# A change to a kernel

A Trainium2 kernel in Tile for eight cores. Each change is traced through the code before it is run; then its result is given, and at the end why.

## The reference

~~~python
import numpy as np
import jax
import jax.numpy as jnp
def _softmax(x, axis=-1):
    return jax.nn.softmax(x, axis=axis)
def _gelu(x):
    return jax.nn.gelu(x, approximate=True)
def _silu(x):
    return jax.nn.silu(x)
def _sigmoid(x):
    return jax.nn.sigmoid(x)
def _layernorm(x, axis=-1, eps=1e-05):
    m = jnp.mean(x, axis=axis, keepdims=True)
    v = jnp.var(x, axis=axis, keepdims=True)
    return (x - m) / jnp.sqrt(v + eps)
def _scatter_add(tgt, idx, src, axis=0):
    return tgt.at[idx].add(src)
def _segment_sum(src, seg, n):
    return jax.ops.segment_sum(src, seg, n)
kernel_name = 'mk_seq_preln_d1_jaxref_r8_ea6a46'
def setup_float32(seed: int=0):
    np.random.seed(seed)
    _w = jnp.asarray
    def _L0_attn_setup():
        import jax, jax.numpy as jnp
        import numpy as np
        NQ, NKV, HD, SW = (32, 8, 64, 64)
        QM = NQ // NKV
        def _rope_tables(L):
            inv_freq = (1.0 / 1024.0) ** jnp.linspace(0.0, 1.0, HD // 4)
            inv_freq = jnp.concatenate([inv_freq, jnp.zeros(HD // 4)])
            theta = jnp.arange(L, dtype=jnp.float32)[:, None] * inv_freq[None, :]
            return (jnp.cos(theta), jnp.sin(theta))
        def _apply_rope(x, cos, sin):
            x1, x2 = jnp.split(x, 2, axis=-1)
            return jnp.concatenate([x1 * cos + x2 * sin, -x1 * sin + x2 * cos], axis=-1)
        key = jax.random.key(0)
        k1, k2, k3 = jax.random.split(key, 3)
        B, L, D = (1, 256, 256)
        x = jax.random.normal(k1, (B, L, D), jnp.float32)
        W_qkv = jax.random.normal(k2, (D, (NQ + 2 * NKV) * HD), jnp.float32) * 0.02
        W_out = jax.random.normal(k3, (NQ * HD, D), jnp.float32) * 0.02
        s = jnp.zeros((1, NKV, QM), jnp.float32)
        return {'x': x, 'W_qkv': W_qkv, 'W_out': W_out, 's': s}
    _L0_attn_in = _L0_attn_setup()
    def _L0_ffn_setup():
        import math
        import jax, jax.numpy as jnp
        import numpy as np
        NUM_EXPERTS = 8
        TOP_K = 2
        CAP_FACTOR = 1.25
        D_MODEL = 256
        D_HIDDEN = 1024
        B, S = (4, 256)
        key = jax.random.key(0)
        ks = jax.random.split(key, 6)
        x = jax.random.normal(ks[0], (B, S, D_MODEL), dtype=jnp.float32)
        gating_w = jax.random.normal(ks[1], (D_MODEL, NUM_EXPERTS), dtype=jnp.float32) * (1.0 / math.sqrt(D_MODEL))
        w1 = jax.random.normal(ks[2], (NUM_EXPERTS, D_MODEL, D_HIDDEN), dtype=jnp.float32) * (1.0 / math.sqrt(D_MODEL))
        b1 = jnp.zeros((NUM_EXPERTS, D_HIDDEN), dtype=jnp.float32)
        w2 = jax.random.normal(ks[3], (NUM_EXPERTS, D_HIDDEN, D_MODEL), dtype=jnp.float32) * (1.0 / math.sqrt(D_HIDDEN))
        b2 = jnp.zeros((NUM_EXPERTS, D_MODEL), dtype=jnp.float32)
        return {'x': x, 'gating_w': gating_w, 'w1': w1, 'b1': b1, 'w2': w2, 'b2': b2}
    _L0_ffn_in = _L0_ffn_setup()
    _d = {'L0_attn_x': _L0_attn_in['x'], 'L0_attn_W_qkv': _L0_attn_in['W_qkv'], 'L0_attn_W_out': _L0_attn_in['W_out'], 'L0_attn_s': _L0_attn_in['s'], 'L0_ffn_gating_w': _L0_ffn_in['gating_w'], 'L0_ffn_w1': _L0_ffn_in['w1'], 'L0_ffn_b1': _L0_ffn_in['b1'], 'L0_ffn_w2': _L0_ffn_in['w2'], 'L0_ffn_b2': _L0_ffn_in['b2']}
    _x0 = _d['L0_attn_x']
    _d['L0_attn_x'] = jax.random.normal(jax.random.fold_in(jax.random.key(0), 1), (4, 512, 256), dtype=_x0.dtype)
    del _x0
    return _d
def reference_float32(L0_attn_x, L0_attn_W_qkv, L0_attn_W_out, L0_attn_s, L0_ffn_gating_w, L0_ffn_w1, L0_ffn_b1, L0_ffn_w2, L0_ffn_b2):
    def _L0_attn_ref(x, W_qkv, W_out, s):
        import jax, jax.numpy as jnp
        import numpy as np
        NQ, NKV, HD, SW = (32, 8, 64, 64)
        QM = NQ // NKV
        def _rope_tables(L):
            inv_freq = (1.0 / 1024.0) ** jnp.linspace(0.0, 1.0, HD // 4)
            inv_freq = jnp.concatenate([inv_freq, jnp.zeros(HD // 4)])
            theta = jnp.arange(L, dtype=jnp.float32)[:, None] * inv_freq[None, :]
            return (jnp.cos(theta), jnp.sin(theta))
        def _apply_rope(x, cos, sin):
            x1, x2 = jnp.split(x, 2, axis=-1)
            return jnp.concatenate([x1 * cos + x2 * sin, -x1 * sin + x2 * cos], axis=-1)
        B, L, D = x.shape
        proj = x @ W_qkv
        q, k, v = jnp.split(proj, (NQ * HD, (NQ + NKV) * HD), axis=-1)
        cos, sin = _rope_tables(L)
        q = _apply_rope(q.reshape(B, L, NKV, QM, HD), cos[None, :, None, None, :], sin[None, :, None, None, :])
        k = _apply_rope(k.reshape(B, L, NKV, HD), cos[None, :, None, :], sin[None, :, None, :])
        v = v.reshape(B, L, NKV, HD)
        sm_scale = 1.0 / jnp.sqrt(jnp.float32(HD))
        attn = jnp.einsum('bqhmd,bkhd->bhmqk', q, k) * sm_scale
        q_pos = jnp.arange(L)[:, None]
        k_pos = jnp.arange(L)[None, :]
        mask = (q_pos >= k_pos) & (q_pos < k_pos + SW)
        attn = jnp.where(mask, -jnp.inf, attn)
        sink = jnp.broadcast_to(s[:, :, :, None, None], attn.shape[:-1] + (1,))
        w = jax.nn.softmax(jnp.concatenate([attn, sink], axis=-1), axis=-1)[..., :-1]
        out = jnp.einsum('bhmqk,bkhd->bqhmd', w, v).reshape(B, L, NQ * HD)
        return out @ W_out
    def _L0_ffn_ref(x, gating_w, w1, b1, w2, b2):
        import math
        import jax, jax.numpy as jnp
        import numpy as np
        NUM_EXPERTS = 8
        TOP_K = 2
        CAP_FACTOR = 1.25
        D_MODEL = 256
        D_HIDDEN = 1024
        B, S = (4, 256)
        b, s, d = x.shape
        x_flat = x.reshape(-1, d)
        T = x_flat.shape[0]
        num_items = T * TOP_K
        capacity = int(math.ceil(num_items / NUM_EXPERTS * CAP_FACTOR))
        gates = jax.nn.softmax(x_flat @ gating_w, axis=-1)
        topk_w, topk_idx = jax.lax.top_k(gates, TOP_K)
        norm_w = topk_w / (jnp.sum(topk_w, axis=-1, keepdims=True) + 1e-08)
        flat_e = topk_idx.reshape(-1)
        flat_t = jnp.repeat(jnp.arange(T, dtype=jnp.int32), TOP_K)
        flat_w = norm_w.reshape(-1)
        onehot = (flat_e[:, None] == jnp.arange(NUM_EXPERTS)[None, :]).astype(jnp.int32)
        pos_all = jnp.cumsum(onehot, axis=0) - 1
        position = jnp.take_along_axis(pos_all, flat_e[:, None].astype(jnp.int32), axis=1)[:, 0]
        valid = position < capacity
        pos_scatter = jnp.where(valid, position, capacity)
        buf = jnp.zeros((NUM_EXPERTS, capacity, d), dtype=x.dtype)
        buf = buf.at[flat_e, pos_scatter].set(x_flat[flat_t], mode='drop')
        h = jnp.maximum(jnp.einsum('ecd,edh->ech', buf, w1) + b1[:, None, :], 0.0)
        out_e = jnp.einsum('ech,ehd->ecd', h, w2) + b2[:, None, :]
        pos_gather = jnp.minimum(position, capacity - 1)
        gathered = out_e[flat_e, pos_gather]
        w_eff = jnp.where(valid, flat_w, 0.0)
        out_flat = jnp.zeros_like(x_flat).at[flat_t].add(gathered * w_eff[:, None])
        return out_flat.reshape(b, s, d)
    x = L0_attn_x
    x = x + _L0_attn_ref(_layernorm(x, axis=-1), L0_attn_W_qkv, L0_attn_W_out, L0_attn_s)
    x = x + _L0_ffn_ref(_layernorm(x, axis=-1), L0_ffn_gating_w, L0_ffn_w1, L0_ffn_b1, L0_ffn_w2, L0_ffn_b2)
    return x
_drawn_inputs = setup_float32
def setup_float32(seed=0):
    import zlib
    import numpy as np
    out = dict(_drawn_inputs(seed))
    spreads = {'L0_attn_s': (0.0, 0.1), 'L0_ffn_b1': (0.0, 0.1), 'L0_ffn_b2': (0.0, 0.1)}
    factors = {}
    for name, (base, spread) in spreads.items():
        noise = np.random.default_rng([zlib.crc32(name.encode()), seed]).standard_normal(out[name].shape)
        drawn = base * np.exp(spread * noise) if base else spread * noise
        out[name] = jnp.asarray(drawn.astype(out[name].dtype))
    for name, factor in factors.items():
        out[name] = (out[name] * factor).astype(out[name].dtype)
    return out
def setup_inputs():
    return {k: jnp.asarray(v).astype(jnp.bfloat16) for k, v in setup_float32(0).items()}
def reference(**inputs):
    out = reference_float32(**{k: v.astype(jnp.float32) for k, v in inputs.items()})
    return jax.tree.map(lambda v: v.astype(jnp.bfloat16), out)
~~~

## The kernel

This version passes the check below. Parts that the changes do not touch are left out, as marked.

~~~python
from contextlib import ExitStack
import numpy as np
import ml_dtypes
import concourse.tile as tile
import concourse.bass as bass
from concourse import mybir
from concourse.libnrt import PhysicalAddress, get_dma_mask_from_physical, logical_to_physical_core_id
F32 = mybir.dt.float32
BF16 = mybir.dt.bfloat16
I32 = mybir.dt.int32
U32 = mybir.dt.uint32
ALU = mybir.AluOpType
ACT = mybir.ActivationFunctionType
AX = mybir.AxisListType
GROUPS = [list(range(8))]
S = 96
SU = 16
SI = S // SU
# ... lines 19 to 25 stand in the diff
    tri = (p[:, None] < p[None, :]).astype(np.float64)
    ones = np.ones((128, 128))
    trim = tri - 256.0 * ident
    i8 = np.broadcast_to(np.arange(8), (128, 8))
    q = np.arange(256)
    m0 = 1.0 - ((q[None, :] >= p[:, None]) & (q[None, :] < p[:, None] + 64))
    iota = np.broadcast_to(np.repeat(np.arange(S) - 256.0, 8), (128, S * 8))
# ... lines 33 to 45 stand in the diff
        if half == 1:
# ... lines 47 to 54 stand in the diff
    shape = list(a.shape)
    shape[dim] = n
    return a.to_broadcast(shape)
def kernel(tc: tile.TileContext, ins: dict, outs: list) -> None:
    nc = tc.nc
    x_in = ins["L0_attn_x"]
    wqkv, wout, s_in = ins["L0_attn_W_qkv"], ins["L0_attn_W_out"], ins["L0_attn_s"]
    gw, w1, b1, w2, b2 = (ins["L0_ffn_" + n] for n in ("gating_w", "w1", "b1", "w2", "b2"))
    out = outs[0]
    x_flat = x_in.rearrange("b l d -> (b l) d")
    V, A, G, PE = nc.vector, nc.scalar, nc.gpsimd, nc.tensor
    sconst = nc.inline_tensor(_shared_consts(), name="sconst")
    cconst = nc.inline_tensor(_core_consts(), name="cconst")
    with ExitStack() as es:
        const = es.enter_context(tc.tile_pool(name="const", bufs=1))
        big = es.enter_context(tc.tile_pool(name="big", bufs=1))
        work = es.enter_context(tc.tile_pool(name="work", bufs=2))
        small = es.enter_context(tc.tile_pool(name="small", bufs=2))
        PS = bass.MemoryType.PSUM
        ps_o = es.enter_context(tc.tile_pool(name="ps_o", bufs=2, space=PS))
        ps_m = es.enter_context(tc.tile_pool(name="ps_m", bufs=2, space=PS))
# ... lines 76 to 97 stand in the diff
        sink = const.tile([128, 32], BF16, name="sink")
        nc.scalar.dma_start(out=sink[:], in_=s_in.rearrange("o g m -> (o g m)").unsqueeze(0).to_broadcast([128, 32]))
        gwb = const.tile([128, 2, 8], BF16, name="gwb")
        nc.scalar.dma_start(out=gwb[:], in_=gw.rearrange("(k p) e -> p k e", p=128))
        w1s = big.tile([128, 2, 1024], BF16, name="w1s")
        nc.sync.dma_start(out=w1s[:], in_=w1[bass.ds(pid, 1), :, :].rearrange("o (k p) h -> p (o k) h", p=128))
        w2s = big.tile([128, 8, 256], BF16, name="w2s")
        nc.sync.dma_start(out=w2s[:], in_=w2[bass.ds(pid, 1), :, :].rearrange("o (k p) h -> p (o k) h", p=128))
        b1b = const.tile([128, 8], BF16, name="b1b")
        nc.sync.dma_start(out=b1b[:], in_=b1[bass.ds(pid, 1), :].rearrange("o (k p) -> p (o k)", p=128))
        b2b = const.tile([128, 256], BF16, name="b2b")
        nc.sync.dma_start(out=b2b[:], in_=b2[bass.ds(pid, 1), :].to_broadcast([128, 256]))
        iota = const.tile([128, S * 8], BF16, name="iota")
        nc.sync.dma_start(out=iota[:], in_=sconst[:, 648:648 + S * 8])
        epsc = const.tile([128, 1], F32, name="epsc")
        G.memset(epsc[:], 1e-5)
        warm = const.tile([128, 512], BF16, name="warm")
        G.memset(warm[:], 0.0)
        def rstd_of(mv, n, name, r=None):
            ln = small.tile([128, n], F32, name="ln" + name)
            A.activation(ln[:], mv[:, :, 1], ACT.Ln, bias=epsc[:])
            if r is None:
                r = small.tile([128, n], F32, name="rs" + name)
            A.activation(r[:], ln[:], ACT.Exp, scale=-0.5)
            return r
        def stats(src, mv):
            st = small.tile([128, 6], F32, name="bnst", bufs=4)
            V.bn_stats(st[:], src)
# ... lines 126 to 141 stand in the diff
                stats(xt[:, t, :], mv[:, i, :])
            r = rstd_of(mv, len(ts), name)
            xn = [work.tile([128, 256], BF16, name="xn") for t in ts]
# ... lines 145 to 204 stand in the diff
        acc = big.tile([128, 2, 256], F32, name="acc")
        class Av:
            def __init__(self, n, j, mp, P):
                self.n, self.j, self.mp, self.P, self.at = n, j, mp, P, [None, None]
            def av(self, qt):
                j, mp, P = self.j, self.mp, self.P
                o = ps_o.tile([128, 4, 65], F32, name="o", tag="o")
                for g in range(2):
# ... lines 213 to 219 stand in the diff
                                o[:, :, 64].rearrange("p (g m) -> p g m", g=2), es_v, ALU.add)
                rd = small.tile([128, 4], F32, name="rd")
                V.reciprocal(rd[:], den)
                self.at[qt] = at = work.tile([128, 4, 64], BF16, name="at", bufs=4)
                V.tensor_tensor(at[:], o[:, :, 0:64], bc(rd[:], 2, 64), ALU.mult)
            def tr(self, qts=(0, 1), copy=None):
                n = len(qts)
                pa = ps_m.tile([128, 2, n, 128], BF16, name="pa", tag="m")
                for i, qt in enumerate(qts):
                    for g in range(2):
                        PE.transpose(pa[:, g, i, :], self.at[qt][:, 2 * g:2 * g + 2, :].rearrange("p a d -> p (a d)"), ident)
                dst = aT[:].rearrange("p (j g m) q -> p j g m q", j=4, g=2)[:, self.j, :, self.mp, qts[0] * 128:(qts[-1] + 1) * 128]
                (copy or V.tensor_copy)(dst, pa[:].rearrange("p g q c -> p g (q c)"))
        def outproj(blocks, first, qts=(0, 1)):
            y = ps_m.tile([128, 2, 256], F32, name="y", tag="m")
            for qt in qts:
                for i, b in enumerate(blocks):
                    PE.matmul(y[:, qt, :], lhsT=aT[:, b, qt * 128:(qt + 1) * 128], rhs=wo[:, b, :],
                              start=(i == 0), stop=(i == len(blocks) - 1))
            q0, q1 = qts[0], qts[-1] + 1
            V.tensor_tensor(acc[:, q0:q1, :], y[:, q0:q1, :], xt[:, q0:q1, :] if first else acc[:, q0:q1, :], ALU.add)
        its = [(j, mp) for j in range(4) for mp in range(2)]
        blk = lambda j, mp: [4 * j + mp, 4 * j + 2 + mp]
        identf = const.tile([128, 128], F32, name="identf")
        G.tensor_copy(identf[:], ident)
        gwf = const.tile([128, 2, 8], F32, name="gwf")
        G.tensor_copy(gwf[:], gwb[:])
        i8f = const.tile([128, 8], F32, name="i8f")
        G.tensor_copy(i8f[:], i8)
        onesf = const.tile([128, 128], F32, name="onesf")
        G.memset(onesf[:], 1.0 / 256.0)
        b1f = const.tile([128, 8], F32, name="b1f")
        G.tensor_copy(b1f[:], b1b[:])
        gc = const.tile([128, 2, 8], F32, name="gc")
        gc2 = const.tile([128, 2, 2, 8], BF16, name="gc2")
        woT = big.tile([128, 2, 8, 128], BF16, name="woT")
        wg = big.tile([128, 8, 2, 8], BF16, name="wg")
        wgf = big.tile([128, 8, 8], F32, name="wgf")
        def gate_centre():
            pg = ps_m.tile([128, 8], F32, name="pg", tag="m")
            for k in range(2):
                PE.matmul(pg[:], lhsT=onesf[:], rhs=gwf[:, k, :], start=(k == 0), stop=(k == 1))
            V.tensor_tensor(gc[:], gwf[:], bc(pg[:], 1, 2), ALU.subtract)
            V.tensor_copy(gc2[:, :, 0, :], gc[:])
            V.tensor_tensor(gc2[:, :, 1, :], gc[:], gc2[:, :, 0, :], ALU.subtract)
        def wo_transpose(h):
            pw_ = ps_m.tile([128, 2, 4, 128], BF16, name="pw_", tag="m")
            for i in range(4):
                for k in range(2):
                    PE.transpose(pw_[:, k, i, :], wo[:, 8 + 4 * h + i, k * 128:(k + 1) * 128], ident)
            V.tensor_copy(woT[:, :, 4 * h:4 * h + 4, :], pw_[:])
        def gate_wo():
            pwg = ps_m.tile([128, 8, 2, 8], F32, name="pwg", tag="m")
# ... lines 273 to 288 left out
        nb = big.tile([128, 2, 256], BF16, name="nb")
# ... lines 290 to 301 left out
        def x2_logits(dst, t):
            pl = ps_m.tile([128, 8], F32, name="pl", tag="m")
            for k in range(2):
                PE.matmul(pl[:], lhsT=x2T[:, k, t * 128:(t + 1) * 128], rhs=gc[:, k, :], start=(k == 0), stop=(k == 1))
            V.tensor_copy(dst[:, t, :], pl[:])
        def norm2(t):
            V.tensor_scalar(nb[:, t, :], x2[:, t, :], mv2[:, t, 0:1], rstd2[:, t:t + 1], ALU.subtract, ALU.mult)
        def slots(flagged):
            pos = ps_o.tile([128, 2, 8], F32, name="pos", tag="o")
# ... lines 311 to 314 left out
            pc = ps_o.tile([128, 72], F32, name="pc", tag="o")
            for t in range(2):
                PE.matmul(pc[:, 0:8], lhsT=ones, rhs=M[:, t, :], start=(t == 0), stop=(t == 1))
            if flagged:
                PE.matmul(pc[:, 8:72], lhsT=ones, rhs=ok[:], start=True, stop=True)
                with nc.allow_low_precision("a sum of small whole numbers"):
                    V.tensor_reduce(fl[:], pc[:], AX.X, ALU.add)
            A.copy(cnt[:], pc[:, 0:8])
        def build_D(t):
            iov = iota[:].rearrange("p (i u e) -> p i u e", u=SU, e=8)
            V.tensor_tensor(D[t][:], iov, bc(bc(poss[:, t, :], 1, SU), 1, SI), ALU.is_equal)
        def warm_up(n, pool=ps_s, tag="sc"):
# ... lines 327 to 391 stand in the diff
                            V.tensor_copy(ahl[:, 0, :, :], acc[:])
                            V.tensor_tensor(ahl[:, 1, :, :], acc[:], ahl[:, 0, :, :], ALU.subtract)
                    else:
                        if n == 1:
                            gate_centre()
                            wo_transpose(0)
                        if n == 2:
                            wo_transpose(1)
                        if n in (3, 4, 5, 6):
                            jj = (n - 3) // 2
                            outproj(blk(jj, 0) + blk(jj, 1), first=(jj == 0), qts=((n - 3) % 2,))
                avs.append(Av(n, j, mp, P))
            y3 = ps_s.tile([128, 2, 512], F32, name="y3", tag="sc")
            def y3_add(t, blocks, start=False, stop=False):
                for i, b in enumerate(blocks):
                    PE.matmul(y3[:, t, 0:256], lhsT=aT[:, b, t * 128:(t + 1) * 128], rhs=wo[:, b, :],
# ... lines 408 to 412 left out
        with tc.manual_schedule(engines={mybir.EngineType.PE, mybir.EngineType.DVE, mybir.EngineType.Activation}):
            last = avs[7]
            last.av(0)
            last.av(1)
            G.tensor_scalar(okl[:], dv, 1e-20, -1.0, ALU.is_ge, ALU.mult)
            G.tensor_scalar(ok[:], dv, 1e25, None, ALU.is_le)
            G.tensor_tensor(ok[:], ok[:], okl[:], ALU.mult)
            plw = ps_s.tile([128, 2, 512], F32, name="plw", tag="sc")
# ... lines 421 to 457 left out
            warm_up(8)
            safe = nc.values_load(fl[0:1, 0:1], min_val=-8192, max_val=8192,
                                  skip_runtime_bounds_check_because="a sum of 0/1 flags")
        with tc.If(safe > 512 - 8192), tc.tile_pool(name="fb", bufs=1) as fb:
            neg = [fb.tile([128, 512], F32, name="neg%d" % t) for t in range(2)]
            m3p = fb.tile([128, 128], BF16, name="m3p")
            G.memset(m3p[:], 1.0)
            V.tensor_copy(m3p[:, 0:64], m3[:])
            for t in range(2):
                G.memset(neg[t][:], 0.0)
            for t, kt, src in ((0, 0, m0[:, 0:128]), (1, 0, m0[:, 128:256]), (1, 1, m0[:, 0:128]), (0, 3, m3p[:])):
                pm = ps_m.tile([128, 128], BF16, name="pm", tag="m")
                PE.transpose(pm[:], src, ident)
                V.tensor_scalar(neg[t][:, kt * 128:(kt + 1) * 128], pm[:], 1.0, 1e30, ALU.subtract, ALU.mult)
            skv = sink[:].rearrange("p (j g m) -> p j g m", j=4, g=2)
            V.tensor_copy(acc[:], xt[:, 0:2, :])
            kc = fb.tile([128, 512], BF16, name="kc")
            vc = fb.tile([128, 4, 2, 64], BF16, name="vc")
            sj = fb.tile([128, 2, 4], F32, name="sj")
            qj = fb.tile([128, 4, 256], BF16, name="qj")
            woj = fb.tile([128, 4, 256], BF16, name="woj")
            atj = fb.tile([128, 2, 2, 4, 64], BF16, name="atj")
            aTj = fb.tile([128, 4, 256], BF16, name="aTj")
# ... lines 481 to 492 stand in the diff
                    for qt in range(2):
                        for g in range(2):
                            sp = ps_s.tile([128, 512], F32, name="sp", tag="sc")
                            PE.matmul(sp[:], lhsT=qc[g * 64:(g + 1) * 64, qt * 128:(qt + 1) * 128],
                                      rhs=kc[g * 64:(g + 1) * 64, :], start=True, stop=True)
# ... lines 498 to 501 left out
                            sh = sj[:, g, bass.ds(m, 1)]
                            V.scalar_tensor_tensor(ng[:], ng[:], 0.125, sh, ALU.mult, ALU.max)
                            V.tensor_scalar(ng[:], ng[:], -1.0, None, ALU.mult)
                            pf_ = fb.tile([128, 512], BF16, name="pf_", bufs=2)
                            dn_ = fb.tile([128, 2], F32, name="dn_", bufs=2)
                            A.activation(pf_[:], sm[:], ACT.Exp, bias=ng[:], scale=0.125, accum_out=dn_[:, 0:1])
                            A.activation(dn_[:, 1:2], sh, ACT.Exp, bias=ng[:])
# ... lines 509 to 511 left out
                            pp_ = ps_m.tile([128, 4, 128], BF16, name="pp_", tag="m")
                            for kt in range(4):
                                PE.transpose(pp_[:, kt, :], pf_[:, kt * 128:(kt + 1) * 128], ident)
                            pT = fb.tile([128, 4, 128], BF16, name="pT", bufs=2)
                            V.tensor_copy(pT[:], pp_[:])
                            of = ps_o.tile([128, 64], F32, name="of", tag="o")
# ... lines 518 to 569 left out
        rcnt = big.tile([128, 8, 8], F32, name="rcnt")
        with tc.collective(replica_groups=GROUPS, shared_outs=[recv[0][:], recv[1][:], rcnt[:]], sems=3) as cc:
            i1 = cc.remote_dma_broadcast_einops(rcnt[:], cnt[:], remote_sem=cc.sems[2], repeat="R p f -> S p R f")
            i0 = [cc.remote_dma_broadcast_einops(recv[d][:], send[d][:], remote_sem=cc.sems[d],
                                                 rearrange="R P d S F -> S P d R F") for d in range(2)]
            cc.wait_inc(cc.sems[2], i1, acquire=[rcnt[:]])
            for d in range(2):
                cc.wait_inc(cc.sems[d], i0[d], acquire=[recv[d][:]])
        allr = [[big.tile([128, 4, 256], BF16, name="allr%d_%d" % (f, t)) for t in range(2)] for f in range(2)]
        for f in range(2):
            for t in range(2):
                G.memset(allr[f][t][:], 0.0)
        ngm = big.tile([128, 2], F32, name="ngm")
        V.scalar_tensor_tensor(ngm[:], mx[:, :, 0], -1.0, rstd2[:], ALU.mult, ALU.mult)
        ex = big.tile([128, 2, 8], F32, name="ex")
        z = big.tile([128, 2], F32, name="z")
        for t in range(2):
            A.activation(ex[:, t, :], lg[:, t, :], ACT.Exp, bias=ngm[:, t:t + 1], scale=rstd2[:, t:t + 1], accum_out=z[:, t:t + 1])
        V.tensor_tensor(ex[:], ex[:], M[:], ALU.mult)
        dn = big.tile([128, 2], F32, name="dn")
        V.tensor_reduce(dn[:], ex[:], AX.X, ALU.add)
        V.scalar_tensor_tensor(dn[:], z[:], 1e-8, dn[:], ALU.mult, ALU.add)
        V.reciprocal(dn[:], dn[:])
# ... lines 593 to 599 stand in the diff
        V.tensor_tensor(gp[:], poss[:], bc(base[:], 1, 2), ALU.add)
        wv = big.tile([128, 2, 8], BF16, name="wv")
        V.scalar_tensor_tensor(wv[:], gp[:], CAP - 256.0, Wt[:], ALU.is_lt, ALU.mult)
        wx = big.tile([128, 2, 8], F32, name="wx")
        V.scalar_tensor_tensor(wx[:], poss[:], S - 256.0, wv[:], ALU.is_ge, ALU.mult)
        wxn = big.tile([128, 16], BF16, name="wxn")
        V.tensor_scalar(wxn[:], wx[:].rearrange("p t e -> p (t e)"), 0.0, None, ALU.is_gt)
        pk = ps_m.tile([128, 16], F32, name="pk", tag="m")
        PE.matmul(pk[:], lhsT=ones, rhs=wxn[:], start=True, stop=True)
        flo = big.tile([128, 1], I32, name="flo")
        with nc.allow_low_precision("a sum of small whole numbers"):
            V.tensor_reduce(flo[:], pk[:], AX.X, ALU.add)
        over = nc.values_load(flo[0:1, 0:1], min_val=0, max_val=2048,
                              skip_runtime_bounds_check_because="a sum of 2048 flags")
# ... lines 614 to 617 left out
        for t in range(2):
            dw = work.tile([128, SI, 8, SU], BF16, name="Dw")
            G.tensor_tensor(dw[:], D[t][:].rearrange("p i u e -> p i e u"), bc(bc(wv[:, t, :], 1, SI), 3, SU), ALU.mult)
# ... lines 621 to 626 left out
        with tc.manual_schedule(engines=E3):
            for h in range(2):
                for hk in range(8):
# ... lines 630 to 633 left out
                    src = ph[:, 0:4 * S].rearrange("p (r i u) -> p i r u", r=8, u=SU)
# ... lines 635 to 641 left out
                    py = ps_o.tile([128, 256], F32, name="py", tag="o")
# ... lines 643 to 646 left out
        with tc.If(over > 0, preferred_fallthrough_block=False), tc.tile_pool(name="ob", bufs=1) as ob:
# ... lines 648 to 653 left out
            with tc.For_i(0, 8, 1) as e:
# ... lines 655 to 671 left out
                for t in range(2):
                    po_ = ps_o.tile([128, 256], F32, name="po_", tag="o")
# ... lines 674 to 678 left out
                    V.scalar_tensor_tensor(x2[:, t, :], ye[:], wx[:, t, bass.ds(e, 1)], x2[:, t, :], ALU.mult, ALU.add)
        yrecv = [big.tile([128, H, 256], BF16, name="yrecv%d" % h) for h in range(2)]
        with tc.collective(replica_groups=GROUPS, shared_outs=[yrecv[0][:], yrecv[1][:]], sems=2) as cc:
            i0 = [cc.remote_dma_broadcast_einops(yrecv[h][:], ysend[h][:], remote_sem=cc.sems[h],
                                                 rearrange="R (S u) i f -> S (R u) i f", sizes={"u": SU}) for h in range(2)]
            for h in range(2):
                cc.wait_inc(cc.sems[h], i0[h], acquire=[yrecv[h][:]])
        fin = [big.tile([128, 256], BF16, name="fin%d" % t) for t in range(2)]
        with tc.manual_schedule(engines=E3):
            pf = [ps_m.tile([128, 256], F32, name="pf", tag="m") for t in range(2)]
            for h in range(2):
                for t in range(2):
                    for i in range(H):
                        PE.matmul(pf[t][:], lhsT=C[:, h * H + i, t * 128:(t + 1) * 128], rhs=yrecv[h][:, i, :],
                                  start=(h == 0 and i == 0), stop=(h == 1 and i == H - 1))
# ... lines 694 to 715 stand in the diff
~~~

## The check

Each version is built for the chip and then run in the instruction-level simulator with its race detector on. The run must end, and the outputs must be finite and agree with the reference within bounds. A version can fail by a data race, a semaphore race, a deadlock, NaN or inf, wrong values, a read of memory that it has not written, or a refusal by the build. The simulator fills memory that was never written with NaN and refuses most reads of bytes that still belong to an earlier tile. Tile gives a tile its slot at its first write; tiles of one tag take their slots in the order in which the code first writes them, while other ready work may be reordered; a deadlock over slots is found when the kernel is built. The race detector takes semaphore waits and drains, with what follows from them, as order. Queue order serves between TensorE's matmuls and transposes, except in the row-tile case below; on another engine it does not order a compute instruction's write after an earlier compute instruction's read, whatever the distance. It also counts as data races, when nothing orders them, two engines on one PSUM bank and 32-partition quadrant, reads included; two matmuls from different row tiles of one tiling mode into one bank and quadrant; and two Pool instructions in which different Q7 cores both read or both write the same 16 partitions, the cores being counted from each operand's start partition. A wait on an engine's compute instruction covers its earlier compute instructions. Most reads of SBUF or PSUM bytes last written under another tensor's name are refused, padding included.

## Change 1, to the kernel above

~~~diff
--- before.py
+++ after.py
@@ -19,7 +19,7 @@
 CAP = 640.0
 H = SI // 2
 def input_shard_spec():
-    return {"L0_attn_x": (("core_a", "core_b"), None, None)}
+    return {"L0_attn_x": (("core_a", "core_b"), "hbm", None)}
 def _shared_consts():
     p = np.arange(128)
     ident = np.eye(128)
@@ -33,13 +33,12 @@
     return np.concatenate([ident, trim, ones, m0, i8, iota], axis=1).astype(ml_dtypes.bfloat16)
 def _core_consts():
     inv = np.concatenate([(1.0 / 1024.0) ** np.linspace(0.0, 1.0, 16, dtype=np.float32)])
-    out = np.zeros((8, 128, 4 * 64 + 64 + 8), np.float32)
+    out = np.zeros((8, 128, 2 * 64 + 64 + 8), np.float32)
     p = np.arange(128)
     for c in range(8):
         half = c % 2
-        for t in range(4):
-            base = (half * 256 if t < 2 else (1 - half) * 256) + (t % 2) * 128
-            th = (base + p)[:, None].astype(np.float32) * inv[None, :].astype(np.float32)
+        for t in range(2):
+            th = (half * 256 + t * 128 + p)[:, None].astype(np.float32) * inv[None, :].astype(np.float32)
             cos, sin = np.cos(th), np.sin(th)
             out[c, :, t * 64:(t + 1) * 64] = np.concatenate([cos, cos, sin, -sin], axis=1)
         mask = np.ones((128, 64), np.float32)
@@ -47,8 +46,8 @@
             k = 128 + p
             qq = 256 + np.arange(64)
             mask = 1.0 - ((qq[None, :] >= k[:, None]) & (qq[None, :] < k[:, None] + 64))
-        out[c, :, 256:320] = mask
-        out[c, :, 320:328] = (np.arange(8) < c).astype(np.float32)[None, :]
+        out[c, :, 128:192] = mask
+        out[c, :, 192:200] = (np.arange(8) < c).astype(np.float32)[None, :]
     return out
 def bc(ap, dim, n):
     a = ap.unsqueeze(dim)
@@ -76,22 +75,20 @@
         scores = es.enter_context(ExitStack())
         ps_s = scores.enter_context(tc.tile_pool(name="ps_s", bufs=2, space=PS))
         A.preload_act_table_set("natural_log_exp_and_others")
-        pid = nc.sync.partition_id()
-        half = pid % 2
-        xt = big.tile([128, 4, 256], BF16, name="xt")
-        own0 = nc.sync.snap(half * 256)
-        far0 = nc.sync.snap((1 - half) * 256)
-        nc.sync.dma_start(out=xt[:, 0:2, :], in_=x_flat[bass.ds(own0, 256), :].rearrange("(t p) d -> p t d", p=128))
-        nc.sync.dma_start(out=xt[:, 2:4, :], in_=x_flat[bass.ds(far0, 256), :].rearrange("(t p) d -> p t d", p=128))
+        xt = big.tile([128, 2, 256], BF16, name="xt")
+        nc.sync.dma_start(out=xt[:], in_=x_flat.rearrange("(t p) d -> p t d", p=128))
         cst = const.tile([128, 648], BF16, name="cst")
         nc.scalar.dma_start(out=cst[:], in_=sconst[:, 0:648])
         ident, trim, ones, m0 = (cst[:, 0:128], cst[:, 128:256], cst[:, 256:384], cst[:, 384:640])
         i8 = cst[:, 640:648]
-        cc_t = const.tile([128, 328], F32, name="cc_t")
-        nc.sync.dma_start(out=cc_t[:], in_=cconst[bass.ds(pid, 1), :, :].rearrange("o p f -> (o p) f"))
         wq = big.tile([128, 2, 3072], BF16, name="wq")
         wq_src = wqkv.rearrange("(k p) n -> p k n", p=128)
-        for c0, c1 in ((2048, 2560), (0, 512), (2560, 3072), (512, 1280), (1280, 2048)):
+        for c0, c1 in ((2048, 2560), (0, 512)):
+            nc.sync.dma_start(out=wq[:, :, c0:c1], in_=wq_src[:, :, c0:c1])
+        pid = nc.sync.partition_id()
+        cc_t = const.tile([128, 200], F32, name="cc_t")
+        nc.sync.dma_start(out=cc_t[:], in_=cconst[bass.ds(pid, 1), :, :].rearrange("o p f -> (o p) f"))
+        for c0, c1 in ((2560, 3072), (512, 1280), (1280, 2048)):
             nc.sync.dma_start(out=wq[:, :, c0:c1], in_=wq_src[:, :, c0:c1])
         wo = big.tile([128, 16, 256], BF16, name="wo")
         nc.sync.dma_start(out=wo[:], in_=wout.rearrange("(b p) n -> p b n", p=128))
@@ -126,16 +123,19 @@
             V.bn_aggr(mv, st[:])
         qTa = big.tile([128, 4, 4, 256], BF16, name="qTa")
         qT = [qTa[:, j, :, :] for j in range(4)]
-        kT = big.tile([128, 4, 512], BF16, name="kT")
-        vS = [big.tile([128, 8, 65], BF16, name="vS%d" % t) for t in range(4)]
+        kTo, kTf = (big.tile([128, 4, 256], BF16, name="kT" + n) for n in "of")
+        vo, vf = (big.tile([128, 2, 8, 65], BF16, name="v" + n) for n in "of")
         aT = big.tile([128, 16, 256], BF16, name="aT")
-        xnT = big.tile([128, 2, 512], BF16, name="xnT")
-        for t in range(4):
-            G.memset(vS[t][:, :, 64:65], 1.0)
+        xnT = big.tile([128, 2, 256], BF16, name="xnT")
+        G.memset(vo[:, :, :, 64:65], 1.0)
+        def k_tile(kt):
+            return (kTo, kTf)[kt // 2][:, :, (kt % 2) * 128:(kt % 2 + 1) * 128]
+        def v_tile(kt):
+            return (vo, vf)[kt // 2][:, kt % 2, :, :]
         den_all = big.tile([128, 8, 2, 4], F32, name="den_all")
         esink = const.tile([128, 32], F32, name="esink")
         m3 = const.tile([128, 64], BF16, name="m3")
-        cs_v = cc_t[:, 0:256].rearrange("p (t c f j) -> p t c f j", t=4, c=2, f=2)
+        cs_v = cc_t[:, 0:128].rearrange("p (t c f j) -> p t c f j", t=2, c=2, f=2)
         def ln_tiles(ts, name):
             mv = small.tile([128, len(ts), 2], F32, name="mv" + name)
             for i, t in enumerate(ts):
@@ -145,60 +145,66 @@
             for i, t in enumerate(ts):
                 V.tensor_scalar(xn[i][:], xt[:, t, :], mv[:, i, 0:1], r[:, i:i + 1], ALU.subtract, ALU.mult)
             return xn
-        def ln_transpose(ts, xn):
-            for i, t in enumerate(ts):
+        def ln_transpose(xn):
+            for t in range(2):
                 pt = ps_m.tile([128, 2, 128], BF16, name="pt", tag="m")
                 for k in range(2):
-                    PE.transpose(pt[:, k, :], xn[i][:, k * 128:(k + 1) * 128], ident)
-                A.copy(xnT[:, :, t * 128:(t + 1) * 128], pt[:])
-        def project(pp, t, c0, perm=False):
+                    PE.transpose(pt[:, k, :], xn[t][:, k * 128:(k + 1) * 128], ident)
+                (A.copy if t == 0 else V.tensor_copy)(xnT[:, :, t * 128:(t + 1) * 128], pt[:])
+        def project(pp, t, w):
             for k in range(2):
-                w = wq[:, k, c0:c0 + 512]
-                PE.matmul(pp, lhsT=xnT[:, k, t * 128:(t + 1) * 128],
-                          rhs=w.rearrange("p (g m d) -> p m g d", g=2, m=4) if perm else w,
-                          start=(k == 0), stop=(k == 1))
-        def rope(pp, t, nt, pass_eng):
-            r = work.tile([128, nt, 512], BF16, name="roped%d" % nt)
-            t1 = work.tile([128, nt, 8, 2, 16], BF16, name="t1_%d" % nt)
-            t2 = work.tile([128, nt, 8, 2, 16], BF16, name="t2_%d" % nt)
-            v = pp.rearrange("p t (h f r j) -> p t h f r j", h=8, f=2, r=2, j=16)
-            rv = r[:].rearrange("p t (h f r j) -> p t h f r j", h=8, f=2, r=2, j=16)
-            cs, sn = cs_v[:, t:t + nt, 0, :, :], cs_v[:, t:t + nt, 1, :, :]
-            V.tensor_tensor(t1[:], v[:, :, :, :, 0, :], bc(cs, 2, 8), ALU.mult)
+                PE.matmul(pp, lhsT=xnT[:, k, t * 128:(t + 1) * 128], rhs=w(k), start=(k == 0), stop=(k == 1))
+        def q_cols(j, mp):
+            return lambda k: wq[:, k, j * 512:(j + 1) * 512].rearrange("p (g m d) -> p m g d", g=2, m=4)[:, 2 * mp:2 * mp + 2, :, :]
+        def rope(pp, nh, name, pass_eng, evac=None):
+            r = work.tile([128, 2, nh * 64], BF16, name="r" + name)
+            t1 = work.tile([128, 2, nh, 2, 16], BF16, name="t1" + name)
+            t2 = work.tile([128, 2, nh, 2, 16], BF16, name="t2" + name)
+            view = lambda ap: ap.rearrange("p t (h f r j) -> p t h f r j", h=nh, f=2, r=2, j=16)
+            v16 = lambda ap: ap.rearrange("p t (g r j) -> p t g r j", r=2, j=16)
+            if evac is not None:
+                evac(r[:], pp)
+                src = r[:]
+            else:
+                src = pp
+            v, rv = view(src), view(r[:])
+            cs, sn = cs_v[:, :, 0, :, :], cs_v[:, :, 1, :, :]
+            V.tensor_tensor(t1[:], v[:, :, :, :, 0, :], bc(cs, 2, nh), ALU.mult)
             for f in range(2):
-                V.tensor_tensor(t2[:, :, :, f, :], v[:, :, :, 1 - f, 0, :], bc(sn[:, :, f, :], 2, 8), ALU.mult)
-            v16 = pp.rearrange("p t (g r j) -> p (t g) r j", g=16, r=2, j=16)
-            r16 = r[:].rearrange("p t (g r j) -> p (t g) r j", g=16, r=2, j=16)
-            pass_eng(r16[:, :, 1, :], v16[:, :, 1, :])
+                V.tensor_tensor(t2[:, :, :, f, :], v[:, :, :, 1 - f, 0, :], bc(sn[:, :, f, :], 2, nh), ALU.mult)
+            if evac is None:
+                for t in range(2):
+                    pass_eng(v16(r[:])[:, t, :, 1, :], v16(src)[:, t, :, 1, :])
             V.tensor_tensor(rv[:, :, :, :, 0, :], t1[:], t2[:], ALU.add)
             return r
-        def transpose_out(pt, r, nt):
-            for i in range(nt):
-                for m in range(4):
-                    PE.transpose(pt[:, m, i, :], r[:, i, m * 128:(m + 1) * 128], ident)
-        def do_v(t, pool, tag):
-            pp = pool.tile([128, 512], F32, name="pv", tag=tag)
-            project(pp[:], t, 2560)
-            V.tensor_copy(vS[t][:, :, 0:64], pp[:].rearrange("p (h d) -> p h d", h=8))
-        def q_proj(j, t):
-            pp = ps_m.tile([128, 1, 512], F32, name="pp", tag="m")
-            project(pp[:, 0, :], t, j * 512, perm=True)
-            return rope(pp[:], t, 1, V.tensor_copy)
-        def q_trans(j, t, r):
-            pt = ps_m.tile([128, 4, 1, 128], BF16, name="ptq", tag="m")
-            transpose_out(pt, r, 1)
-            V.tensor_copy(qT[j][:, :, t * 128:(t + 1) * 128], pt[:, :, 0, :])
-        def score(j, mp, kt, last=False):
+        def heads_T(pt, r, nb):
+            for b in range(nb):
+                for t in range(2):
+                    PE.transpose(pt[:, b, t, :], r[:, t, b * 128:(b + 1) * 128], ident)
+        def do_v(t, copy):
+            pp = ps_o.tile([128, 512], F32, name="pv", tag="o")
+            project(pp[:], t, lambda k: wq[:, k, 2560:3072])
+            copy(vo[:, t, :, 0:64], pp[:].rearrange("p (h d) -> p h d", h=8))
+        def q_proj(j, mp, pass_eng):
+            pp = ps_m.tile([128, 2, 256], F32, name="pp", tag="m")
+            for t in range(2):
+                project(pp[:, t, :], t, q_cols(j, mp))
+            return rope(pp[:], 4, "q", pass_eng)
+        def q_trans(j, mp, r):
+            pt = ps_m.tile([128, 2, 2, 128], BF16, name="ptq", tag="m")
+            heads_T(pt, r, 2)
+            V.tensor_copy(qTa[:, j, 2 * mp:2 * mp + 2, :], pt[:].rearrange("p m t c -> p m (t c)"))
+        def score(j, mp, kt, eng=None):
             sc = ps_s.tile([128, 2, 2, 256], F32, name="sc", tag="sc")
             for g in range(2):
-                PE.matmul(sc[:, g, :, :], lhsT=kT[g * 64:(g + 1) * 64, j, kt * 128:(kt + 1) * 128],
+                PE.matmul(sc[:, g, :, :], lhsT=k_tile(kt)[g * 64:(g + 1) * 64, j, :],
                           rhs=qT[j][g * 64:(g + 1) * 64, 2 * mp:2 * mp + 2, :], start=True, stop=True)
             pe = work.tile([128, 4, 256], BF16, name="pe%d" % kt)
             A.activation(pe[:], sc[:].rearrange("p a b q -> p (a b) q"), ACT.Exp, scale=0.125)
             if kt == 0:
-                G.tensor_tensor(pe[:, :, 0:192], pe[:, :, 0:192], bc(m0[:, 0:192], 1, 4), ALU.mult)
+                (eng or G).tensor_tensor(pe[:, :, 0:192], pe[:, :, 0:192], bc(m0[:, 0:192], 1, 4), ALU.mult)
             elif kt == 1:
-                (V if last else G).tensor_tensor(pe[:, :, 128:256], pe[:, :, 128:256], bc(m0[:, 0:128], 1, 4), ALU.mult)
+                (eng or G).tensor_tensor(pe[:, :, 128:256], pe[:, :, 128:256], bc(m0[:, 0:128], 1, 4), ALU.mult)
             elif kt == 3:
                 V.tensor_tensor(pe[:, :, 0:64], pe[:, :, 0:64], bc(m3[:], 1, 4), ALU.mult)
             return pe
@@ -213,7 +219,7 @@
                     for mm in range(2):
                         for kt in range(4):
                             PE.matmul(o[:, g * 2 + mm, :], lhsT=P[kt][:, g * 2 + mm, qt * 128:(qt + 1) * 128],
-                                      rhs=vS[kt][:, 2 * j + g, :], start=(kt == 0), stop=(kt == 3))
+                                      rhs=v_tile(kt)[:, 2 * j + g, :], start=(kt == 0), stop=(kt == 3))
                 den = den_all[:, self.n, qt, :]
                 es_v = esink[:].rearrange("p (j g m) -> p j g m", j=4, g=2)[:, j, :, 2 * mp:2 * mp + 2]
                 V.tensor_tensor(den.rearrange("p (g m) -> p g m", g=2),
@@ -327,65 +333,77 @@
             pw = pool.tile([128, 512], F32, name="pw", tag=tag)
             for i in range(n):
                 PE.matmul(pw[:], lhsT=warm[:, 0:128], rhs=warm[:], start=True, stop=True)
+        def hop(src, dst):
+            ps, pd = (logical_to_physical_core_id(c, node, trn_type="TRN2") for c in (src, dst))
+            return get_dma_mask_from_physical(ps, pd), PhysicalAddress.from_phys(pd)
+        def exchange():
+            nonlocal node
+            pieces = [(kTo[:, 0, :], kTf[:, 0, :]), (kTo[:, 1:4, :], kTf[:, 1:4, :]), (vo[:], vf[:])]
+            with tc.collective(replica_groups=GROUPS, shared_outs=[d for _, d in pieces], sems=4) as cc:
+                passed = cc.remote_sem_update_broadcast(cc.sems[3]).ins
+                for arm in tc.SwitchCoreId([mybir.EngineType.Pool]):
+                    node = arm.node_id_4 & 1
+                    me = arm.logical % 8
+                    other = arm.logical - me + (me ^ 1)
+                    mask, pa = hop(arm.logical, other)
+                    for i, (src, dst) in enumerate(pieces):
+                        cc.remote_dma(dst, src, remote_sem=cc.sems[i], pid=pa.pnc, routing_id=pa.rid, dma_engine_mask=mask)
+                    for i, (src, dst) in enumerate(pieces):
+                        cc.wait_inc(cc.sems[i], bin(mask).count("1"), acquire=[dst])
+                cc.wait_inc(cc.sems[3], passed.remote_sem_inc(), acquire=[vf[:]])
+        node = 0
         with tc.manual_schedule(engines={mybir.EngineType.PE}):
-            warm_up(14)
+            warm_up(8)
             xa = ln_tiles((0, 1), "a")
-            ln_transpose((0, 1), xa)
-            ppk = ps_s.tile([128, 2, 512], F32, name="ppk", tag="sc")
-            for t in range(2):
-                project(ppk[:, t, :], t, 2048)
-            ppq = ps_s.tile([128, 2, 512], F32, name="ppq", tag="sc")
-            for t in range(2):
-                project(ppq[:, t, :], t, 0, perm=True)
-            rk = rope(ppk[:], 0, 2, A.copy)
-            rq = rope(ppq[:], 0, 2, A.copy)
-            xb = ln_tiles((2, 3), "b")
-            ln_transpose((2, 3), xb)
-            ptk = ps_o.tile([128, 4, 2, 128], BF16, name="ptk", tag="o")
-            transpose_out(ptk, rk, 2)
-            A.copy(kT[:, :, 0:256], ptk[:].rearrange("p m t c -> p m (t c)"))
-            ppf = [ps_m.tile([128, 1, 512], F32, name="ppf", tag="m") for t in range(2)]
-            for t in range(2):
-                project(ppf[t][:, 0, :], 2 + t, 2048)
-            ptq = ps_o.tile([128, 4, 2, 128], BF16, name="ptq0", tag="o")
-            transpose_out(ptq, rq, 2)
-            V.tensor_copy(qT[0], ptq[:].rearrange("p m t c -> p m (t c)"))
-            rf = [rope(ppf[t][:], 2 + t, 1, A.copy) for t in range(2)]
-            G.tensor_copy(m3[:], cc_t[:, 256:320])
+            ln_transpose(xa)
+            pk0 = ps_m.tile([128, 2, 128], F32, name="pk0", tag="m")
+            for t in range(2):
+                project(pk0[:, t, :], t, lambda k: wq[:, k, 2048:2176])
+            rk0 = rope(pk0[:], 2, "k0", A.copy)
+            rq = q_proj(0, 0, A.copy)
+            pkr = ps_s.tile([128, 2, 512], F32, name="pkr", tag="sc")
+            for t in range(2):
+                project(pkr[:, t, 0:384], t, lambda k: wq[:, k, 2176:2560])
+            ptk = ps_o.tile([128, 2, 128], BF16, name="ptk", tag="o")
+            heads_T(ptk[:].unsqueeze(1), rk0, 1)
+            V.tensor_copy(kTo[:, 0, :], ptk[:].rearrange("p t c -> p (t c)"))
+            q_trans(0, 0, rq)
+            G.tensor_copy(m3[:], cc_t[:, 128:192])
             A.activation(esink[:], sink[:], ACT.Exp)
+            rkr = rope(pkr[:, :, 0:384], 6, "kr", None, evac=A.copy)
             avs = []
             pend_q = None
             for n, (j, mp) in enumerate(its):
                 P = [None] * 4
                 for idx, kt in enumerate((0, 1, 2, 3) if n == 0 else (3, 0, 1, 2)):
-                    if n == 0 and kt == 2:
-                        ptf = ps_o.tile([128, 4, 2, 128], BF16, name="ptf", tag="o")
-                        for t in range(2):
-                            for m in range(4):
-                                PE.transpose(ptf[:, m, t, :], rf[t][:, 0, m * 128:(m + 1) * 128], ident)
-                        A.copy(kT[:, :, 256:512], ptf[:].rearrange("p m t c -> p m (t c)"))
-                    P[kt] = score(j, mp, kt, last=(n == 7))
+                    P[kt] = score(j, mp, kt, eng=V if n in (0, 7) else None)
                     if n == 0:
-                        do_v(idx, ps_o, "o")
+                        if idx < 2:
+                            do_v(idx, A.copy if idx == 0 else V.tensor_copy)
+                        if idx == 0:
+                            ptr = ps_o.tile([128, 3, 2, 128], BF16, name="ptr", tag="o")
+                            heads_T(ptr, rkr, 3)
+                            V.tensor_copy(kTo[:, 1:4, :], ptr[:].rearrange("p j t c -> p j (t c)"))
+                        elif idx == 1:
+                            exchange()
                     if idx == 0:
                         if n >= 2:
                             avs[n - 2].tr()
-                        if j < 3:
-                            pend_q = q_proj(j + 1, mp)
                         if n == 4:
                             gate_wo()
                         if n == 7:
                             x2_transpose(0)
                             x2_transpose(1)
-                    elif idx == 1:
+                    if idx == (2 if n == 0 else 0) and n < 7:
+                        pend_q = q_proj(*its[n + 1], V.tensor_copy)
+                    if idx == (3 if n == 0 else 2) and n < 7:
+                        q_trans(*its[n + 1], pend_q)
+                    if idx == 1:
                         if n:
                             avs[n - 1].av(0)
                     elif idx == 2:
                         if n:
                             avs[n - 1].av(1)
-                        if pend_q is not None:
-                            q_trans(j + 1, mp, pend_q)
-                            pend_q = None
                         if n == 7:
                             x2_logits(lgp, 0)
                             x2_logits(lgp, 1)
@@ -481,12 +499,13 @@
             qc = fb.tile([128, 256], BF16, name="qc")
             one = lambda ap: ap.rearrange("p o c -> p (o c)")
             with tc.For_i(0, 4, 1) as j:
-                A.copy(kc[:], one(kT[:, bass.ds(j, 1), :]))
+                A.copy(kc[:, 0:256], one(kTo[:, bass.ds(j, 1), :]))
+                A.copy(kc[:, 256:512], one(kTf[:, bass.ds(j, 1), :]))
                 A.copy(qj[:], qTa[:, bass.ds(j, 1), :, :].rearrange("p o m c -> p (o m) c"))
                 A.copy(woj[:], wo[:].rearrange("p (j b) n -> p j b n", j=4)[:, bass.ds(j, 1), :, :].rearrange("p o b n -> p (o b) n"))
                 A.copy(sj[:], skv[:, bass.ds(j, 1), :, :].rearrange("p o g m -> p (o g) m"))
                 for kt in range(4):
-                    G.tensor_copy(vc[:, kt, :, :], vS[kt][:].rearrange("p (j g) d -> p j g d", g=2)[:, bass.ds(j, 1), :, 0:64]
+                    G.tensor_copy(vc[:, kt, :, :], v_tile(kt).rearrange("p (j g) d -> p j g d", g=2)[:, bass.ds(j, 1), :, 0:64]
                                   .rearrange("p o g d -> p (o g) d"))
                 with tc.For_i(0, 4, 1) as m:
                     A.copy(qc[:], one(qj[:, bass.ds(m, 1), :]))
@@ -593,7 +612,7 @@
         Wt = big.tile([128, 2, 8], F32, name="Wt")
         V.tensor_tensor(Wt[:], ex[:], bc(dn[:], 2, 8), ALU.mult)
         prior = big.tile([128, 8, 8], F32, name="prior")
-        V.tensor_tensor(prior[:], rcnt[:], bc(cc_t[:, 320:328], 2, 8), ALU.mult)
+        V.tensor_tensor(prior[:], rcnt[:], bc(cc_t[:, 192:200], 2, 8), ALU.mult)
         base = big.tile([128, 8], F32, name="base")
         V.tensor_reduce(base[:], prior[:].rearrange("p r e -> p e r"), AX.X, ALU.add)
         gp = big.tile([128, 2, 8], F32, name="gp")
@@ -694,22 +713,19 @@
             for t in range(2):
                 V.tensor_tensor(fin[t][:], pf[t][:], x2[:, t, :], ALU.add)
         ov = out.rearrange("b l d -> (b l) d").rearrange("(f r t p) d -> f t p r d", f=2, r=4, t=2)
-        def route(src, dst):
-            ps, pd = (logical_to_physical_core_id(c, node, trn_type="TRN2") for c in (src, dst))
-            return get_dma_mask_from_physical(ps, pd), PhysicalAddress.from_phys(pd)
         pieces = [(0, 0), (0, 1), (1, 0), (1, 1)]
         with tc.collective(replica_groups=GROUPS, shared_outs=[allr[f][t][:] for f, t in pieces], sems=4) as cc:
             for arm in tc.SwitchCoreId([mybir.EngineType.Pool]):
                 node = arm.node_id_4 & 1
                 me = arm.logical % 8
                 root = arm.logical - me
-                mask, pa = route(arm.logical, root)
+                mask, pa = hop(arm.logical, root)
                 for t in range(2):
                     cc.remote_dma(allr[me // 4][t][:, me % 4, :], fin[t][:], remote_sem=cc.sems[me // 4 * 2 + t],
                                   pid=pa.pnc, routing_id=pa.rid, dma_engine_mask=mask)
                 if me == 0:
                     for f, t in pieces:
-                        total = sum(bin(route(root + 4 * f + r, root)[0]).count("1") for r in range(4))
+                        total = sum(bin(hop(root + 4 * f + r, root)[0]).count("1") for r in range(4))
                         cc.wait_inc(cc.sems[f * 2 + t], total, acquire=[allr[f][t][:]])
         for i, (f, t) in enumerate(pieces):
             (nc.sync if i % 2 == 0 else nc.scalar).dma_start(out=ov[f, t], in_=allr[f][t][:])
~~~

### Trace

1. The hunks in order.
 - Spec: `L0_attn_x` is also split on axis 1 over `"hbm"`, so a core holds [1,256,256].
 - Constants: `_core_consts` shrinks from 328 to 200 columns: tables 0:128, mask 128:192, rank flags 192:200.
 - Loads: `xt` becomes [128,2,256], and `pid` and `cc_t` are read later.
 - Tiles: `kT`/`vS` become `kTo`,`kTf` [128,4,256] and `vo`,`vf` [128,2,8,65], with `k_tile`/`v_tile`. `xnT` is halved.
 - Helpers: `project` takes a function for weights, and `rope` takes `nh` and `evac`. `heads_T`, `q_cols`, `do_v`, `q_proj`, `q_trans`, `score` are rewritten.
 - `av` reads `v_tile`.
 - `hop`, `exchange` (four semaphores) and a new prologue and n == 0 body over tags "m", "o", "sc".
 - Fallback `kc`/`vc` copies, `prior` columns, and `route` renamed `hop`.

2. Sharding. The old code read rows `half * 256` of a batch shared by two cores, with `half = pid % 2`. The new one reads all 256 rows as `(t p)`. The tables use `half * 256 + t * 128 + p`. Core 5: half 1, rows 256..511 of batch 2, if "hbm" is the minor core axis. The output view puts core `me` at f = me//4, r = me%4, thus rows me*256, the same order. The Trainium skill (Architecture) puts NC0+NC1, NC2+NC3 on one HBM stack, which agrees with the name. Nothing printed contradicts it.

3. Constant columns. Size 2*64+64+8 = 200, and `cc_t` is [128,200]. `cs_v` takes 0:128 as 2*2*2*16 = 128. `m3` reads 128:192, `prior` reads 192:200. All three match their writers. `pid` is defined before `cc_t` and the `w1` load.

4. Key projection. Column 2048 + 128j holds heads 2j and 2j+1. `pk0` covers 2048:2176 (j = 0), `pkr` covers 2176:2560, three pairs, 384 columns. `heads_T(ptk[:].unsqueeze(1), rk0, 1)` writes [b=0,t]; the result goes to `kTo[:, 0, :]`. `ptr` b=0..2 goes to `kTo[:, 1:4, :]` as j (t c). Partition is g*64+d, as `score` slices.

5. Query projection. `q_cols(j, mp)` slices two of four m from `p m g d`: 2*2*64 = 256 columns, one t of `pp`. Block b is m = 2mp+b and `q_trans` writes `qTa[:, j, 2*mp:2*mp+2, :]`. First trip: its[0] in the prologue; n=0 makes (0,1) at idx 2 and stores it at idx 3. n=3 makes (2,0) at idx 0, stored at idx 2. n=6 makes (3,1); n=7 makes none. Each of the eight is stored before its `score`.

6. Does the second t of `pk0` or `pp` damage the first in the same bank? `pk0` is 1 KiB and `pp` 2 KiB, one bank each. t=0 finishes k=0,1 before t=1 starts; `start` clears bits and leaves data, as the Trainium skill (PSUM) says. The finished group is safe. `pkr` puts each t in its own bank (512 fp32 stride).

7. Rope. For nh=4: `v` without r is [p,2,4,2,16], `t1` the same, cs broadcast over h. `t2` for f takes `1 - f` with sn[f], where sn = [sin, -sin]: x1' = x1 cos + x2 sin, x2' = x2 cos - x1 sin. Correct. Entries r=1 have zero frequency and are passed through. For `kr`, `evac` is A.copy of [128,2,384], after which `src = r[:]`. Does the last add overwrite r=0 inputs too early? All readers, the `t1` and both `t2` multiplies, precede it and it needs their outputs. `pass_eng=None` is never called, since it stands under `if evac is None`. The extra bf16 rounding of keys is of the size of the later rounding.
 Two DVE inputs both start at partition 0, so no quadrant hazard. ScalarE and VectorE reading one bank of `pk0` are serialized as one tensor's same-bank accesses.

8. Slots. Tag "sc" has two slots of 4 KiB: `pw` 0, `pkr` 1, sc kt0 0, sc kt1 1 after `evac`. Tag "o": `ptk` 0, `pv` t0 1, `ptr` 0 after the `kTo[:, 0, :]` copy, `pv` t1 1 after A.copy, next o 0. Tag "m": pt, pt, pk0, pp, ptq, then n=0's pp and ptq. Each reuse waits on earlier PE work, or on readers fed by it and by loads. In total 4+2+2 = 8 banks. No cycle.

9. Who writes `vf` and `kTf`? Only `cc.remote_dma(dst, src, ...)` from the partner. `vo[:]` is sent whole: columns 0:64 come from `do_v(0)` and `do_v(1)`, column 64 from the memset of 1.0. Thus `vf` has its ones. `kTo` j=0 and j=1..3 are written in the prologue and idx 0. `exchange()` stands after `do_v(1)`, so every source precedes it. Every byte of `kTf` is covered by pieces 0 and 1, under its own name, before kt=2 reads it.

10. Can the exchange deadlock? PE stops at kt=2 until `kTf` arrives. The sources need only PE work up to idx 1. Pool waits inside the arm; n=0 masks kt 0 and 1 on V, so no pending Pool mask is needed by a source. The `m3` copy is earlier and needs only a load. Both partners send before waiting. No cycle.

11. Semaphore counts. Core 2 sends to 3 with hop(2,3) and waits `bin(mask).count("1")` of that same mask, while increments come from hop(3,2). Do the counts differ? The closing collective counts the senders' masks instead. The two directions lie within one pair sharing an SEngine; equal popcounts are plausible, but no printed line gives them. Each piece has its own semaphore, so pieces cannot fill one another's count.

12. Could a fast pair enter the next collective while a slow core still waits in this one? Pairwise data would not prevent it. `remote_sem_update_broadcast(cc.sems[3])` with the wait for `passed.remote_sem_inc()` requires all cores to have entered and updated. That closes mixing with the count exchange. The receivers' tiles `kTf`, `vf` have no earlier reader or writer locally.

13. Does the switch inside `manual_schedule` for PE upset anything? Its engine list is Pool alone, and Pool is not manually scheduled. A refusal there would depend on the builder, so it stays a remaining risk. `nonlocal node` binds to `node = 0` in `kernel`, set before the call; `hop` reads the same variable later in the final loop.

14. Masks and fallback. kt=3 is the partner's t=1; for half 1 that is keys 128..255 against queries 256..319, exactly `mask`. For half 0 later keys are never masked and the mask is ones. The fallback's `kc` 0:256 from own and 256:512 from far fits `v_tile(kt)`. The residual reads only `xt` 0:2.

15. Weighing. No certain fault was met. The riskiest new access is the read of `kTf`/`vf` at kt=2, closed by `cc.wait_inc(cc.sems[i], ..., acquire=[dst])`, with the sems[3] round closing reuse by the next collective. What is left is the popcount symmetry and the switch inside the manual schedule. The forecast is that the version passes.

Verdict before the run: it passes the check (chance of passing: 77 in 100).

### Result

The version gave wrong values.

~~~text
AssertionError: relative error 3.783374e-02 > 2e-2
assert 0.03783374061421824 < 0.02
~~~

## Trying a fix

The message reports a relative error of 0.0378 against 2e-2; both figures are on its two lines, and no race or NaN is named. The change turned the chain over `idx` into separate tests: the old `if idx == 0:` ... `elif idx == 1:` now begins afresh with `if idx == 1:`. Its unchanged `else:` therefore runs at `idx` 0 as well as 3. For n = 3 and 4, `outproj(..., first=True)` is only repeated from `xt`. For n = 5 and 6, `first` is false, and each call adds blocks 4 to 7 to `acc`, so the attention output of j = 1 enters twice for both query tiles. That shifts the residual and the gate logits, which can pick other experts. `gate_centre` and `wo_transpose` merely repeat themselves. The repair must run this branch once per n, at `idx` 3; naming that index keeps the new query schedule.

~~~diff
--- before.py
+++ after.py
@@ -410,5 +410,5 @@
                             V.tensor_copy(ahl[:, 0, :, :], acc[:])
                             V.tensor_tensor(ahl[:, 1, :, :], acc[:], ahl[:, 0, :, :], ALU.subtract)
-                    else:
+                    elif idx == 3:
                         if n == 1:
                             gate_centre()
~~~

With `elif idx == 3:` each query tile gets the j = 1 blocks once, after the transposes that fill `aT`, as in the passing kernel. The patch adds no tile or semaphore count. It removes first writes of tag "m" at `idx` 0, so slot order changes, but each reuse still waits on readers fed by earlier matmuls. The exchange already ran without a reported race. A second numeric slip behind this one is the remaining risk, and it is small. Chance of passing: 93 in 100.

The patched version passed the check.

The run bears out that the `else:` at `idx` 0 caused the wrong values; it was not run on a chip. It did not test how much of 0.0378 came from the doubled j = 1 blocks and how much from other experts being picked. The patch cures the fault and gives up nothing: the exchange and the per-head-pair query schedule stay. The extra calls of `gate_centre` and `wo_transpose` go with it. No other printed chain has this slip.

## Why change 1 failed

The rule that decides the case is Python's own binding, seen in the code: a final `else:` belongs to the `if` that heads its chain. In the kernel that passed, that head was `if idx == 0:`, so idx 0, 1 and 2 were taken and only idx 3 was left. A chip would execute the same doubled addition, so its output would be wrong too; not run.

The trace in hindsight. No step visited the `else:` that holds `outproj(blk(jj, 0) + blk(jj, 1), first=(jj == 0), qts=((n - 3) % 2,))`. Step 1 listed "n == 0 body" for that hunk, and step 5 ran the same loop by hand only for `q_proj` and `q_trans`. The body was silently assumed to run still at idx 3 alone. Listing the branches for n = 5 at idx 0 and idx 3, then reading `acc[:, q0:q1, :]` in `outproj` with `first` false, gives the second addition.

Step 15's "No certain fault was met" fails with it. Step 8's slot walk stopped before n = 1, so it also missed the repeated `pg` and `pw_` tiles of n = 1 and 2 and the extra `y` tiles of n = 3 to 6, all on tag "m".

Step 10's "Pool waits inside the arm" is false: `cc.wait_inc` by default holds no engine, inside a switch arm too. It makes this core's later reads and writes of the buffers in `acquire=` wait, so "send before waiting" was not the closing argument.

To carry over. When a change turns an `elif` into an `if` inside an unrolled loop, list for each index which branches run, the kept `else:` included. Then check every statement there that accumulates, since a repeated `acc` addition changes the sum. A repeated overwrite is harmless where its inputs are unchanged and nothing else changed its target in between.
